# First version of a hand-synchronised five-engine kernel for gated cross-attention (32 heads) and a top-2 routed low-rank feed-forward, with split float32r products

A Trainium2 kernel in raw Bass, reviewed for correctness before it was run.

## The reference

~~~python
import numpy as np
import jax
import jax.numpy as jnp
def _softmax(x, axis=-1):
    return jax.nn.softmax(x, axis=axis)
def _gelu(x):
    return jax.nn.gelu(x, approximate=True)
def _silu(x):
    return jax.nn.silu(x)
def _sigmoid(x):
    return jax.nn.sigmoid(x)
def _layernorm(x, axis=-1, eps=1e-05):
    m = jnp.mean(x, axis=axis, keepdims=True)
    v = jnp.var(x, axis=axis, keepdims=True)
    return (x - m) / jnp.sqrt(v + eps)
def _scatter_add(tgt, idx, src, axis=0):
    return tgt.at[idx].add(src)
def _segment_sum(src, seg, n):
    return jax.ops.segment_sum(src, seg, n)
kernel_name = 'mk_flamingo_gated_d1_seqx_r8_360318'
def setup_inputs(seed: int=0):
    np.random.seed(seed)
    _w = jnp.asarray
    def _rec_inputs():
        import jax
        import jax.numpy as jnp
        _rk = jax.random.key(seed)
        x = 7.22e-05 + 1 * jax.random.normal(jax.random.fold_in(_rk, 1), (8, 128, 512), jnp.float32)
        _lenS = 128 - jax.random.randint(jax.random.fold_in(_rk, 7), (8,), 0, max(1, 128 // 4) + 1, jnp.int32)
        _lenS2 = 128 - jax.random.randint(jax.random.fold_in(_rk, 8), (8,), 0, max(1, 128 // 4) + 1, jnp.int32)
        _ctx_4096P = jax.random.normal(jax.random.fold_in(_rk, 11), (8, 16, 512), jnp.float32)
        _ctx_4096c = jax.random.dirichlet(jax.random.fold_in(_rk, 511), 0.3 * jnp.ones((16,), jnp.float32), (8, 128))
        _ctx_4096t = jnp.einsum('bsk,bkd->bsd', _ctx_4096c, _ctx_4096P)
        _ctx_4096t = _ctx_4096t * jax.lax.rsqrt(jnp.mean(jnp.square(_ctx_4096t)) + 1e-12) * 0.953939
        ctx_4096 = 4.13588e-05 + 0.999923 * (_ctx_4096t + 0.3 * jax.random.normal(jax.random.fold_in(_rk, 611), (8, 128, 512), jnp.float32))
        _validS = jnp.arange(128)[None, :] < _lenS[:, None]
        _validS2 = jnp.arange(128)[None, :] < _lenS2[:, None]
        _causal = jnp.tril(jnp.ones((128, 128), dtype=bool))
        mask_BxSxS2_bk0 = jnp.logical_not(jnp.broadcast_to(_validS2[:, None, :], (8, 128, 128)))
        _g = jax.random.normal(jax.random.fold_in(_rk, 9001), (2, 1), jnp.float32)
        _g = jnp.sign(_g) * jnp.maximum(jnp.abs(_g), 1.0) + (_g == 0) * 1.0
        g_xattn = _g[0]
        g_ffn = _g[1]
        return (x, ctx_4096, mask_BxSxS2_bk0, g_xattn, g_ffn)
    x, ctx_4096, mask_BxSxS2_bk0, g_xattn, g_ffn = _rec_inputs()
    def _L0_xattn_setup():
        import jax, jax.numpy as jnp
        import numpy as np
        B, LQ, LK, D, H, DH = (2, 128, 128, 512, 32, 128)
        EPS = 1e-05
        def _rmsnorm(x, weight):
            var = jnp.mean(jnp.square(x), axis=-1, keepdims=True)
            return x * jax.lax.rsqrt(var + EPS) * weight
        key = jax.random.key(seed)
        ks = jax.random.split(key, 8)
        scale = 0.02
        return {'hidden_states': jax.random.normal(ks[0], (B, LQ, D), jnp.float32), 'key_value_states': jax.random.normal(ks[1], (B, LK, D), jnp.float32), 'attention_mask': jax.random.randint(ks[2], (B, LQ, LK), 0, 2) > 0, 'position_bias': jax.random.normal(ks[3], (H, LQ, LK), jnp.float32), 'ln_weight': jnp.ones((D,), jnp.float32), 'w_q': jax.random.normal(ks[4], (H * DH, D), jnp.float32) * scale, 'w_k': jax.random.normal(ks[5], (H * DH, D), jnp.float32) * scale, 'w_v': jax.random.normal(ks[6], (H * DH, D), jnp.float32) * scale, 'w_out': jax.random.normal(ks[7], (D, H * DH), jnp.float32) * scale}
    _L0_xattn_all = _L0_xattn_setup()
    _L0_xattn_in = {k: v for k, v in _L0_xattn_all.items() if k in ('position_bias', 'ln_weight', 'w_q', 'w_k', 'w_v', 'w_out')}
    del _L0_xattn_all
    def _L0_ffn_setup():
        import jax, jax.numpy as jnp
        import numpy as np
        BATCH, TOK, DIM, OUT = (4, 256, 512, 512)
        E, R, TOP_K = (8, 16, 2)
        SCALING = 16.0 / R
        key = jax.random.key(seed)
        ks = jax.random.split(key, 6)
        return {'x': jax.random.normal(ks[0], (BATCH, TOK, DIM), dtype=jnp.float32), 'W_base': jax.random.normal(ks[1], (OUT, DIM), dtype=jnp.float32) / np.sqrt(DIM), 'b_base': jax.random.normal(ks[2], (OUT,), dtype=jnp.float32) * 0.01, 'W_gate': jax.random.normal(ks[3], (E, DIM), dtype=jnp.float32) * 0.01, 'A': jax.random.normal(ks[4], (E, R, DIM), dtype=jnp.float32) / np.sqrt(DIM), 'B': jax.random.normal(ks[5], (OUT, OUT // OUT * R * 0 + R), dtype=jnp.float32)[None].repeat(E, 0) * 0.0 + jax.random.normal(ks[5], (E, OUT, R), dtype=jnp.float32) * 0.02}
    _L0_ffn_all = _L0_ffn_setup()
    _L0_ffn_in = {k: v for k, v in _L0_ffn_all.items() if k in ('W_base', 'b_base', 'W_gate', 'A', 'B')}
    del _L0_ffn_all
    return {'x': x, 'ctx_4096': ctx_4096, 'mask_BxSxS2_bk0': mask_BxSxS2_bk0, 'g_xattn': g_xattn, 'g_ffn': g_ffn, 'L0_xattn_position_bias': _L0_xattn_in['position_bias'], 'L0_xattn_ln_weight': _L0_xattn_in['ln_weight'], 'L0_xattn_w_q': _L0_xattn_in['w_q'], 'L0_xattn_w_k': _L0_xattn_in['w_k'], 'L0_xattn_w_v': _L0_xattn_in['w_v'], 'L0_xattn_w_out': _L0_xattn_in['w_out'], 'L0_ffn_W_base': _L0_ffn_in['W_base'], 'L0_ffn_b_base': _L0_ffn_in['b_base'], 'L0_ffn_W_gate': _L0_ffn_in['W_gate'], 'L0_ffn_A': _L0_ffn_in['A'], 'L0_ffn_B': _L0_ffn_in['B']}
def reference(x, ctx_4096, mask_BxSxS2_bk0, g_xattn, g_ffn, L0_xattn_position_bias, L0_xattn_ln_weight, L0_xattn_w_q, L0_xattn_w_k, L0_xattn_w_v, L0_xattn_w_out, L0_ffn_W_base, L0_ffn_b_base, L0_ffn_W_gate, L0_ffn_A, L0_ffn_B):
    import jax
    import jax.numpy as jnp
    def _L0_xattn_ref(hidden_states, key_value_states, attention_mask, position_bias, ln_weight, w_q, w_k, w_v, w_out):
        import jax, jax.numpy as jnp
        import numpy as np
        B, LQ, LK, D, H, DH = (2, 128, 128, 512, 32, 128)
        EPS = 1e-05
        def _rmsnorm(x, weight):
            var = jnp.mean(jnp.square(x), axis=-1, keepdims=True)
            return x * jax.lax.rsqrt(var + EPS) * weight
        x = _rmsnorm(hidden_states, ln_weight)
        b, lq, _ = x.shape
        lk = key_value_states.shape[1]
        h_q = (x @ w_q.T).reshape(b, lq, H, DH)
        h_k = (key_value_states @ w_k.T).reshape(b, lk, H, DH)
        h_v = (key_value_states @ w_v.T).reshape(b, lk, H, DH)
        score = jnp.einsum('bqhd,bkhd->bhqk', h_q, h_k)
        score = score + position_bias[None]
        m = attention_mask[:, None]
        score = jnp.where(m, score, -jnp.inf)
        score = jax.nn.softmax(score, axis=-1)
        score = jnp.where(m, score, 0.0)
        attn = jnp.einsum('bhqk,bkhd->bqhd', score, h_v).reshape(b, lq, H * DH)
        out = attn @ w_out.T
        return hidden_states + out
    def _L0_ffn_ref(x, W_base, b_base, W_gate, A, B):
        import jax, jax.numpy as jnp
        import numpy as np
        BATCH, TOK, DIM, OUT = (4, 256, 512, 512)
        E, R, TOP_K = (8, 16, 2)
        SCALING = 16.0 / R
        result = jnp.einsum('bnd,od->bno', x, W_base) + b_base
        logits = jnp.einsum('bnd,ed->bne', x, W_gate)
        probs = jax.nn.softmax(logits.astype(jnp.float32), axis=-1)
        top_p, top_i = jax.lax.top_k(probs, TOP_K)
        top_p = top_p / jnp.sum(top_p, axis=-1, keepdims=True)
        top_p = top_p.astype(x.dtype)
        route_w = jnp.sum(jax.nn.one_hot(top_i, E, dtype=x.dtype) * top_p[..., None], axis=-2)
        h = jnp.einsum('bnd,erd->bner', x, A)
        hw = h * route_w[..., None]
        delta = jnp.einsum('bner,eor->bno', hw, B)
        return result + delta * SCALING
    x = x + jnp.tanh(g_xattn[0]) * _L0_xattn_ref(_layernorm(x, axis=-1), ctx_4096, mask_BxSxS2_bk0, L0_xattn_position_bias, L0_xattn_ln_weight, L0_xattn_w_q, L0_xattn_w_k, L0_xattn_w_v, L0_xattn_w_out)
    x = x + jnp.tanh(g_ffn[0]) * _L0_ffn_ref(_layernorm(x, axis=-1), L0_ffn_W_base, L0_ffn_b_base, L0_ffn_W_gate, L0_ffn_A, L0_ffn_B)
    return x
_drawn_inputs = setup_inputs
def setup_inputs(seed=0):
    import zlib
    import numpy as np
    out = dict(_drawn_inputs(seed))
    spreads = {'L0_xattn_ln_weight': (1.0, 0.558)}
    factors = {'L0_ffn_b_base': 8.0}
    for name, (base, spread) in spreads.items():
        noise = np.random.default_rng([zlib.crc32(name.encode()), seed]).standard_normal(out[name].shape)
        drawn = base * np.exp(spread * noise) if base else spread * noise
        out[name] = jnp.asarray(drawn.astype(out[name].dtype))
    for name, factor in factors.items():
        out[name] = (out[name] * factor).astype(out[name].dtype)
    return out
~~~

## The kernel

A first version; none has passed the check yet.

The kernel computes the whole layer in one program. It does layer norm and RMS norm, 32 heads of masked attention with position bias, an output projection accumulated in SBUF, then a second norm and a base projection plus top-2 routed low-rank experts. Large products use float32r operands split into a high and a low part, with three matmuls per product to keep near-fp32 accuracy. Heads are software-pipelined: step `h` projects and scores head `h + 1` while it finishes head `h`. The two `proj` banks are shared by the q/k, v and output projections under counted semaphores, and the middle heads run in a hardware loop.

~~~python
from contextlib import ExitStack
import concourse.bass as bass
from concourse import mybir
ALU = mybir.AluOpType
ACT = mybir.ActivationFunctionType
F32 = mybir.dt.float32
F32R = mybir.dt.float32r
U8 = mybir.dt.uint8
U32 = mybir.dt.uint32
AX_X = mybir.AxisListType.X
P = 128
B = 8
D = 512
C = D // P
H = 32
GH = 4
G = H // GH
T = B * P
HALF = B // 2
E = 8
R = 16
ER = E * R
AG = ER + E
EPS = 1e-5
MASKED = -1e30
LAST = H - 1
BANK = 512
def split_before(h):
    if isinstance(h, int) and h < 0:
        return 8
    if isinstance(h, int) and h > 28:
        return {29: 126, 30: 129, 31: 132, 32: 134}[h]
    return 4 * h + 10
def split_q(h):
    if isinstance(h, int) and h < 3:
        return 5 + 2 * h
    return 4 * h + 1
def stage_count(n):
    if isinstance(n, int) and n > 28:
        return {29: 1040, 30: 1072, 31: 1072}[n]
    return 32 * n + 128
def bias_count(h, parity):
    return 8 * h + (16 if parity == 0 else 8)
def program(nc, x, ctx, mask, gates, bias, ln_w, w_q, w_k, w_v, w_o, w_base, b_base, w_ag, w_b, out):
    with ExitStack() as stack:
        def sb(name, shape, dt=F32):
            return stack.enter_context(nc.sbuf_tensor(name, shape, dt))
        def pb(name):
            return stack.enter_context(nc.psum_tensor(name, [P, BANK], F32))
        def sem(name):
            return stack.enter_context(nc.semaphore(name))
        xT_hi, xT_lo = sb("xT_hi", [P, C, T], F32R), sb("xT_lo", [P, C, T], F32R)
        ctxT_hi, ctxT_lo = sb("ctxT_hi", [P, C, T], F32R), sb("ctxT_lo", [P, C, T], F32R)
        acc = sb("acc", [P, B, D])
        wq_hi, wq_lo = sb("wq_hi", [P, 2, C, P], F32R), sb("wq_lo", [P, 2, C, P], F32R)
        wk_hi, wk_lo = sb("wk_hi", [P, 2, C, P], F32R), sb("wk_lo", [P, 2, C, P], F32R)
        wv_hi, wv_lo = sb("wv_hi", [P, C, GH * P], F32R), sb("wv_lo", [P, C, GH * P], F32R)
        wo_hi, wo_lo = sb("wo_hi", [P, 2, D], F32R), sb("wo_lo", [P, 2, D], F32R)
        ag_hi, ag_lo = sb("ag_hi", [P, C, AG], F32R), sb("ag_lo", [P, C, AG], F32R)
        stage = sb("stage", [P, 2, 4, D])
        qT, kT = sb("qT", [P, T]), sb("kT", [P, T])
        v = sb("v", [P, B, GH * P])
        probs, probsT = sb("probs", [P, B, P]), sb("probsT", [P, B, P])
        attn_hi, attn_lo = sb("attn_hi", [P, 2, T], F32R), sb("attn_lo", [P, 2, T], F32R)
        pos_bias = sb("pos_bias", [P, 2, P])
        mask8 = sb("mask8", [P, B, P], U8)
        mask_bias, full_bias = sb("mask_bias", [P, B, P]), sb("full_bias", [P, B, P])
        row_any = sb("row_any", [P, B])
        neg_max, sums, sums_inv, prob_scale = (sb(n, [P, B]) for n in ("neg_max", "sums", "sums_inv", "prob_scale"))
        ident = sb("ident", [P, P])
        ln_w_sb = sb("ln_w_sb", [P, C])
        gates_sb, gates_tanh = sb("gates_sb", [P, 2]), sb("gates_tanh", [P, 2])
        b_base_sb = sb("b_base_sb", [P, D])
        half_neg = sb("half_neg", [P, B])
        experts = sb("experts", [P, E])
        stats, moments = sb("stats", [P, B, 6]), sb("moments", [P, B, 2])
        var_eps, rstd, rms_in, rms_inv, x_scale = (
            sb(n, [P, B]) for n in ("var_eps", "rstd", "rms_in", "rms_inv", "x_scale"))
        logits, top8, top_i = sb("logits", [P, 2, E]), sb("top8", [P, 2, 8]), sb("top_i", [P, 2, 8], U32)
        top_f = sb("top_f", [P, 2, 2])
        gap, ratio, ratio1, w_first, w_second = (
            sb(n, [P, 2]) for n in ("gap", "ratio", "ratio1", "w_first", "w_second"))
        route1, route2, route = (sb(n, [P, 2, E]) for n in ("route1", "route2", "route"))
        hw = sb("hw", [P, 2, ER])
        hwT_hi, hwT_lo = sb("hwT_hi", [P, 2, P], F32R), sb("hwT_lo", [P, 2, P], F32R)
        wb_hi = wq_hi[:, 0, :, :].rearrange("p c n -> p (c n)")
        wb_lo = wq_lo[:, 0, :, :].rearrange("p c n -> p (c n)")
        ag_raw = stage[:, 1, 2:4, :].rearrange("p a n -> p (a n)")[:, 0:C * AG]
        x_norm = [probs[:, 0:4, :], probs[:, 4:8, :], probsT[:, 0:4, :], probsT[:, 4:8, :]]
        ctx_raw = [v[:, b, :].rearrange("p (c t) -> p c t", c=C) for b in range(B)]
        proj = [pb("proj0"), pb("proj1")]
        score = [pb("score0"), pb("score1")]
        turned = [pb("turned0"), pb("turned1")]
        attended = [pb("attended0"), pb("attended1")]
        stage_loaded = [sem("stage_loaded0"), sem("stage_loaded1")]
        bias_loaded = [sem("bias_loaded0"), sem("bias_loaded1")]
        ctx_loaded = [sem(f"ctx_loaded{i}") for i in range(4)]
        x_loaded = [sem("x_loaded0"), sem("x_loaded1")]
        small_loaded = sem("small_loaded")
        out_stored = sem("out_stored")
        hi_made, lo_made = sem("hi_made"), sem("lo_made")
        ident_made, consts_made, mask_made, mask_chain = (
            sem(n) for n in ("ident_made", "consts_made", "mask_made", "mask_chain"))
        ctx_hi_made, ctx_lo_made = sem("ctx_hi_made"), sem("ctx_lo_made")
        ln_chain, ln_pow = sem("ln_chain"), sem("ln_pow")
        x_normed, x_turned, x_hi_made, x_lo_made = (
            sem(n) for n in ("x_normed", "x_turned", "x_hi_made", "x_lo_made"))
        h_made, tanh_made = sem("h_made"), sem("tanh_made")
        qk_projected, qk_copied = sem("qk_projected"), sem("qk_copied")
        v_projected, v_copied = sem("v_projected"), sem("v_copied")
        bias_made = sem("bias_made")
        scores_made, scores_biased, max_made = sem("scores_made"), sem("scores_biased"), sem("max_made")
        exp_made, sums_inverted, scale_made = sem("exp_made"), sem("sums_inverted"), sem("scale_made")
        probs_scaled, probs_turned, probsT_copied = (
            sem(n) for n in ("probs_scaled", "probs_turned", "probsT_copied"))
        attn_made, attn_hi_made, attn_lo_made = sem("attn_made"), sem("attn_hi_made"), sem("attn_lo_made")
        out_projected, out_added = sem("out_projected"), sem("out_added")
        x1_made, f_chain, f_var, f_pow = sem("x1_made"), sem("f_chain"), sem("f_var"), sem("f_pow")
        y_made, y_turned, y_hi_made, y_lo_made = (
            sem(n) for n in ("y_made", "y_turned", "y_hi_made", "y_lo_made"))
        ag_projected, base_projected = sem("ag_projected"), sem("base_projected")
        gap_made, ratio_made, hw_made, hw_turned = (
            sem(n) for n in ("gap_made", "ratio_made", "hw_made", "hw_turned"))
        hw_hi_made, hw_lo_made, delta_added = sem("hw_hi_made"), sem("hw_lo_made"), sem("delta_added")
        out_made = sem("out_made")
        def run_steps(eng, step):
            for h in range(GH):
                step(h, h % GH)
            with eng.Fori(1, G - 1) as g:
                for j in range(GH):
                    step(g * GH + j, j)
            for h in range(H - GH, H):
                step(h, h % GH)
        def is_last(h):
            return isinstance(h, int) and h == LAST
        def is_first(h):
            return isinstance(h, int) and h == 0
        def pieces(h, j):
            raw = [stage[:, j % 2, i, :] for i in range(4)]
            four = [r.rearrange("p (c n) -> p c n", c=C) for r in raw]
            p = j % 2
            found = []
            if not (isinstance(h, int) and h < 0):
                found += [(wo_hi[:, p, :], wo_lo[:, p, :], raw[0]),
                          (wv_hi[:, j, :], wv_lo[:, j, :], raw[1])]
            if not isinstance(h, int) or h + 3 <= LAST:
                q = (j + 3) % 2
                found += [(wq_hi[:, q, :, :], wq_lo[:, q, :, :], four[2]),
                          (wk_hi[:, q, :, :], wk_lo[:, q, :, :], four[3])]
            elif h == 29:
                found.append((ag_hi[:, :, :], ag_lo[:, :, :], ag_raw.rearrange("p (c n) -> p c n", c=C)))
            elif h == 30:
                found.append((wb_hi, wb_lo, raw[2]))
            return found
        first_v = [(wv_hi[:, c, :], wv_lo[:, c, :], stage[:, 1, c, :]) for c in range(C)]
        first_qk = []
        for i in range(2):
            for k, (hi, lo) in enumerate(((wq_hi, wq_lo), (wk_hi, wk_lo))):
                raw = stage[:, 0, 2 * i + k, :].rearrange("p (c n) -> p c n", c=C)
                first_qk.append((hi[:, i, :, :], lo[:, i, :, :], raw))
        block = stack.enter_context(nc.Block())
        @block.sync
        def _(sp):
            for c in range(C):
                sp.dma_start(stage[:, 1, c, :], w_v[c, :, :]).then_inc(stage_loaded[1], 16)
            for i in range(4):
                sp.dma_start(v[:, 2 * i:2 * i + 2, :], ctx[:, 2 * i:2 * i + 2, :]).then_inc(ctx_loaded[i], 16)
            for i in range(2):
                sp.dma_start(acc[:, HALF * i:HALF * (i + 1), :],
                             x[HALF * i:HALF * (i + 1), :, :].rearrange("b p d -> p b d")).then_inc(x_loaded[i], 16)
            for i in range(2):
                sp.dma_start(stage[:, 0, 2 * i, :], w_q[i, :, :]).then_inc(stage_loaded[0], 16)
                sp.dma_start(stage[:, 0, 2 * i + 1, :], w_k[i, :, :]).then_inc(stage_loaded[0], 16)
            sp.dma_start(mask8[:, :, :], mask).then_inc(small_loaded, 16)
            sp.dma_start(ln_w_sb[:, :], ln_w).then_inc(small_loaded, 16)
            sp.dma_start(gates_sb[:, :], gates.partition_broadcast(P)).then_inc(small_loaded, 16)
            sp.dma_start(b_base_sb[:, :], b_base.partition_broadcast(P)).then_inc(small_loaded, 16)
            for i in range(2):
                sp.dma_start(pos_bias[:, i, :], bias[i, :, :]).then_inc(bias_loaded[i], 16)
            sp.wait_ge(lo_made, 4)
            sp.dma_start(stage[:, 1, 2, :], w_q[2, :, :]).then_inc(stage_loaded[1], 16)
            sp.dma_start(stage[:, 1, 3, :], w_k[2, :, :]).then_inc(stage_loaded[1], 16)
            def step(n, j):
                p = j % 2
                sp.wait_ge(lo_made, split_before(n - 1))
                sp.dma_start(stage[:, p, 0, :], w_o[n, :, :]).then_inc(stage_loaded[p], 16)
                wide = w_base[j, :, :] if isinstance(n, int) and n >= H - GH else w_v[n + GH, :, :]
                sp.dma_start(stage[:, p, 1, :], wide).then_inc(stage_loaded[p], 16)
                if not isinstance(n, int) or n + 3 <= LAST:
                    sp.dma_start(stage[:, p, 2, :], w_q[n + 3, :, :]).then_inc(stage_loaded[p], 16)
                    sp.dma_start(stage[:, p, 3, :], w_k[n + 3, :, :]).then_inc(stage_loaded[p], 16)
                elif n == 29:
                    sp.dma_start(ag_raw, w_ag).then_inc(stage_loaded[p], 16)
                elif n == 30:
                    sp.dma_start(stage[:, p, 2, :], w_b).then_inc(stage_loaded[p], 16)
                if not isinstance(n, int) or n + 2 <= LAST:
                    sp.wait_ge(bias_made, n + 1)
                    sp.dma_start(pos_bias[:, p, :], bias[n + 2, :, :]).then_inc(bias_loaded[p], 16)
            run_steps(sp, step)
            for i, n in ((0, 31), (1, 32)):
                sp.wait_ge(lo_made, split_before(n))
                sp.dma_start(stage[:, i, :, :],
                             x[HALF * i:HALF * (i + 1), :, :].rearrange("b p d -> p b d")
                             ).then_inc(stage_loaded[i], 16)
            for t in range(B):
                sp.wait_ge(out_made, t + 1)
                sp.dma_start(out[t, :, :], acc[:, t, :]).then_inc(out_stored, 16)
            sp.wait_ge(out_stored, 16 * B)
        @block.gpsimd
        def _(pool):
            pool.memset(ident[:, :], 0.0).then_inc(ident_made, 1)
            pool.memset(half_neg[:, :], -0.5).then_inc(consts_made, 1)
            for e in range(E):
                pool.memset(experts[:, e:e + 1], float(e)).then_inc(consts_made, 1)
            pool.wait_ge(ident_made, 1)
            pool.affine_select(out=ident[:, :], in_=ident[:, :], compare_op=ALU.not_equal, fill=1.0,
                               base=0, pattern=[[-1, P]], channel_multiplier=1).then_inc(ident_made, 1)
            pool.wait_ge(consts_made, 1 + E)
            def make_lo(piece, n):
                hi, lo, raw = piece
                pool.wait_ge(hi_made, n)
                pool.tensor_tensor(lo, raw, hi.bitcast(F32), ALU.subtract).then_inc(lo_made, 1)
            for i, piece in enumerate(first_v):
                make_lo(piece, 1 + i)
            for half in range(2):
                a, b = HALF * half, HALF * (half + 1)
                pool.wait_ge(ln_chain, 4 * half + 1)
                pool.tensor_tensor(rstd[:, a:b], var_eps[:, a:b], half_neg[:, a:b], ALU.pow).then_inc(ln_pow, 1)
                pool.wait_ge(ln_chain, 4 * half + 4)
                pool.tensor_tensor(rms_inv[:, a:b], rms_in[:, a:b], half_neg[:, a:b], ALU.pow).then_inc(ln_pow, 1)
            for i, piece in enumerate(first_qk):
                make_lo(piece, 5 + i)
            def add_bias(h, j):
                p = j % 2
                pool.wait_ge(bias_loaded[p], bias_count(h, p))
                if is_first(h):
                    pool.wait_ge(mask_made, 2)
                else:
                    pool.wait_ge(scores_biased, 2 * h)
                pool.tensor_tensor(full_bias[:, :, :], mask_bias[:, :, :],
                                   pos_bias[:, p, :].unsqueeze(1).broadcast_to([P, B, P]),
                                   ALU.add).then_inc(bias_made, 1)
            add_bias(0, 0)
            def step(h, j):
                found = pieces(h, j)
                n = split_before(h)
                early = 0 if isinstance(h, int) and h < 0 else 2
                for i in range(early):
                    make_lo(found[i], n + 1 + i)
                if not is_last(h):
                    for half in range(2):
                        a, b = HALF * half, HALF * (half + 1)
                        pool.wait_ge(scale_made, 2 * (h + 1) + half + 1)
                        pool.tensor_tensor(probs[:, a:b, :], probs[:, a:b, :],
                                           prob_scale[:, a:b].unsqueeze(2).broadcast_to([P, HALF, P]),
                                           ALU.mult).then_inc(probs_scaled, 1)
                if not isinstance(h, int) or h + 2 <= LAST:
                    add_bias(h + 2, j)
                for i in range(early, len(found)):
                    make_lo(found[i], n + 1 + i)
            step(-1, 3)
            run_steps(pool, step)
            for t in range(B):
                pool.wait_ge(f_var, t + 1)
                pool.tensor_tensor(rstd[:, t:t + 1], var_eps[:, t:t + 1], half_neg[:, t:t + 1],
                                   ALU.pow).then_inc(f_pow, 1)
        @block.scalar
        def _(act):
            def make_hi(piece):
                hi, _, raw = piece
                act.activation(hi, raw, ACT.Copy).then_inc(hi_made, 1)
            def copy_v(g, t):
                act.wait_ge(v_projected, B * g + t + 1)
                if not (isinstance(g, int) and g == 0):
                    act.wait_ge(attn_made, 2 * (GH * g - 1) + t // HALF + 1)
                act.activation(v[:, t, :], proj[t % 2][:, :], ACT.Copy).then_inc(v_copied, 1)
            act.wait_ge(stage_loaded[1], 16 * C)
            for piece in first_v:
                make_hi(piece)
            for b in range(B):
                act.wait_ge(ctx_loaded[b // 2], 16)
                act.activation(ctxT_hi[:, :, b * P:(b + 1) * P], ctx_raw[b], ACT.Copy).then_inc(ctx_hi_made, 1)
            act.wait_ge(stage_loaded[0], 16 * C)
            for piece in first_qk:
                make_hi(piece)
            act.wait_ge(small_loaded, 16 * 4)
            act.activation(gates_tanh[:, :], gates_sb[:, :], ACT.Tanh).then_inc(tanh_made, 1)
            for t in range(HALF):
                copy_v(0, t)
            for t in range(HALF, B):
                copy_v(0, t)
                for b in (2 * (t - HALF), 2 * (t - HALF) + 1):
                    act.wait_ge(x_turned, b + 1)
                    for c in range(C):
                        ins = act.activation(xT_hi[:, c, b * P:(b + 1) * P], turned[b % 2][:, c * P:(c + 1) * P],
                                             ACT.Identity, scale=ln_w_sb[:, c:c + 1])
                    ins.then_inc(x_hi_made, 1)
            def copy_qk(h):
                for k, dst in enumerate((qT, kT)):
                    for half in range(2):
                        act.wait_ge(qk_projected, 4 * h + 2 * k + half + 1)
                        if not is_first(h):
                            act.wait_ge(scores_made, 2 * (h - 1) + half + 1)
                        act.activation(dst[:, half * BANK:(half + 1) * BANK], proj[half][:, :],
                                       ACT.Copy).then_inc(qk_copied, 1)
            def step(h, j):
                found = pieces(h, j)
                before = isinstance(h, int) and h < 0
                act.wait_ge(stage_loaded[j % 2], stage_count(h))
                if not before:
                    if j % 2 == 0 and not is_first(h):
                        act.wait_ge(out_projected, 4 * h)
                    make_hi(found[0])
                    if j == 0:
                        act.wait_ge(v_projected, 2 * h + B)
                    make_hi(found[1])
                if not is_last(h):
                    copy_qk(h + 1)
                if not before:
                    for half in range(2):
                        act.wait_ge(probs_turned, 2 * h + half + 1)
                        if not is_first(h):
                            act.wait_ge(attn_made, 2 * (h - 1) + half + 1)
                        act.activation(probsT[:, HALF * half:HALF * (half + 1), :], turned[half][:, :],
                                       ACT.Copy).then_inc(probsT_copied, 1)
                    for half in range(2):
                        act.wait_ge(attn_made, 2 * h + half + 1)
                        if j % 2 == 0 and half == 0 and not is_first(h):
                            act.wait_ge(out_projected, 4 * h)
                        act.activation(attn_hi[:, j % 2, half * BANK:(half + 1) * BANK], attended[half][:, :],
                                       ACT.Copy).then_inc(attn_hi_made, 1)
                if not is_last(h):
                    for half in range(2):
                        act.wait_ge(max_made, 2 * (h + 1) + half + 1)
                        for b in range(HALF * half, HALF * (half + 1)):
                            ins = act.activation(probs[:, b, :], probs[:, b, :], ACT.Exp, bias=neg_max[:, b:b + 1],
                                                 scale=1.0, accum_out=sums[:, b:b + 1])
                        ins.then_inc(exp_made, 1)
                for piece in found[0 if before else 2:]:
                    make_hi(piece)
                if j == GH - 1 and not before and not is_last(h):
                    for t in range(B):
                        copy_v_next(h, t)
            def copy_v_next(h, t):
                act.wait_ge(v_projected, 2 * (h + 1) + t + 1)
                act.wait_ge(attn_made, 2 * h + t // HALF + 1)
                act.activation(v[:, t, :], proj[t % 2][:, :], ACT.Copy).then_inc(v_copied, 1)
            step(-1, 3)
            run_steps(act, step)
            for t in range(B + 1):
                if t < B:
                    act.wait_ge(y_turned, t + 1)
                    if t >= 2:
                        act.wait_ge(base_projected, t - 1)
                    act.activation(xT_hi[:, :, (t % 2) * P:(t % 2 + 1) * P],
                                   score[t % 2][:, :].rearrange("p (c t) -> p c t", c=C),
                                   ACT.Copy).then_inc(y_hi_made, 1)
                if t >= 1:
                    u = t - 1
                    act.wait_ge(gap_made, u + 1)
                    act.activation(ratio[:, u % 2:u % 2 + 1], gap[:, u % 2:u % 2 + 1], ACT.Exp).then_inc(ratio_made, 1)
                    act.wait_ge(hw_turned, u + 1)
                    if u >= 2:
                        act.wait_ge(delta_added, u - 1)
                    act.activation(hwT_hi[:, u % 2, :], attended[u % 2][:, 0:P], ACT.Copy).then_inc(hw_hi_made, 1)
        @block.vector
        def _(dve):
            dve.wait_ge(small_loaded, 16 * 4)
            dve.tensor_scalar(mask_bias[:, :, :], mask8[:, :, :], -MASKED, MASKED, ALU.mult, ALU.add).then_inc(mask_made, 1)
            dve.tensor_reduce(row_any[:, :], mask8[:, :, :], AX_X, ALU.max).then_inc(mask_made, 1)
            for b in range(B):
                dve.wait_ge(ctx_hi_made, b + 1)
                at = slice(b * P, (b + 1) * P)
                dve.tensor_tensor(ctxT_lo[:, :, at], ctx_raw[b], ctxT_hi[:, :, at].bitcast(F32),
                                  ALU.subtract).then_inc(ctx_lo_made, 1)
            def norm_x(half):
                a, b = HALF * half, HALF * (half + 1)
                dve.wait_ge(x_loaded[half], 16)
                for t in range(a, b):
                    dve.bn_stats(stats[:, t, :], acc[:, t, :]).then_inc(f_chain, 1)
                dve.wait_ge(f_chain, 2 * b - HALF)
                for t in range(a, b):
                    dve.bn_aggr(moments[:, t, :], stats[:, t, :]).then_inc(f_chain, 1)
                dve.wait_ge(f_chain, 2 * b)
                mean, var = moments[:, a:b, 0], moments[:, a:b, 1]
                dve.tensor_scalar(var_eps[:, a:b], var, EPS, None, ALU.add).then_inc(ln_chain, 1)
                dve.wait_ge(ln_pow, 2 * half + 1)
                dve.tensor_tensor(rms_in[:, a:b], var, rstd[:, a:b], ALU.mult).then_inc(ln_chain, 1)
                dve.wait_ge(ln_chain, 4 * half + 2)
                dve.tensor_tensor(rms_in[:, a:b], rms_in[:, a:b], rstd[:, a:b], ALU.mult).then_inc(ln_chain, 1)
                dve.wait_ge(ln_chain, 4 * half + 3)
                dve.tensor_scalar(rms_in[:, a:b], rms_in[:, a:b], EPS, None, ALU.add).then_inc(ln_chain, 1)
                dve.wait_ge(ln_pow, 2 * half + 2)
                dve.tensor_tensor(x_scale[:, a:b], rstd[:, a:b], rms_inv[:, a:b], ALU.mult).then_inc(mask_chain, 1)
                dve.wait_ge(mask_chain, half + 1)
                for t in range(a, b):
                    if half:
                        dve.wait_ge(x_turned, t - HALF + 1)
                    dve.tensor_scalar(x_norm[t % HALF], acc[:, t, :].rearrange("p (c n) -> p c n", c=C),
                                      moments[:, t, 0:1], x_scale[:, t:t + 1],
                                      ALU.subtract, ALU.mult).then_inc(x_normed, 1)
                dve.wait_ge(x_normed, b)
                for t in range(a, b):
                    dve.tensor_scalar(acc[:, t, :], acc[:, t, :], moments[:, t, 0:1], rstd[:, t:t + 1],
                                      ALU.subtract, ALU.mult).then_inc(h_made, 1)
            def x_lo(t):
                dve.wait_ge(x_hi_made, t + 1)
                for c in range(C):
                    at = slice(t * P, (t + 1) * P)
                    ins = dve.scalar_tensor_tensor(out=xT_lo[:, c, at], in0=turned[t % 2][:, c * P:(c + 1) * P],
                                                   scalar=ln_w_sb[:, c:c + 1], in1=xT_hi[:, c, at].bitcast(F32),
                                                   op0=ALU.mult, op1=ALU.subtract)
                ins.then_inc(x_lo_made, 1)
            norm_x(0)
            for t in range(2):
                x_lo(t)
            x_lo(2)
            x_lo(3)
            norm_x(1)
            for t in range(HALF, B):
                x_lo(t)
            def bias_and_max(h, j):
                for half in range(2):
                    a, b = HALF * half, HALF * (half + 1)
                    dve.wait_ge(scores_made, 2 * h + half + 1)
                    dve.wait_ge(bias_made, h + 1)
                    if not is_first(h):
                        dve.wait_ge(probs_turned, 2 * (h - 1) + half + 1)
                    dve.tensor_tensor(probs[:, a:b, :], score[half][:, :].rearrange("p (b k) -> p b k", b=HALF),
                                      full_bias[:, a:b, :], ALU.add).then_inc(scores_biased, 1)
                    dve.wait_ge(scores_biased, 2 * h + half + 1)
                    dve.tensor_reduce(neg_max[:, a:b], probs[:, a:b, :], AX_X, ALU.max,
                                      negate=True).then_inc(max_made, 1)
            def prob_scales(h, half):
                a, b = HALF * half, HALF * (half + 1)
                dve.wait_ge(exp_made, 2 * h + half + 1)
                dve.reciprocal(sums_inv[:, a:b], sums[:, a:b]).then_inc(sums_inverted, 1)
                dve.wait_ge(sums_inverted, 2 * h + half + 1)
                dve.tensor_tensor(prob_scale[:, a:b], sums_inv[:, a:b], row_any[:, a:b], ALU.mult).then_inc(scale_made, 1)
            def add_out(h, t):
                dve.wait_ge(out_projected, 4 * (h - 1) + t + 1)
                dve.tensor_tensor(acc[:, t, :], proj[t % 2][:, :], acc[:, t, :], ALU.add).then_inc(out_added, 1)
            def step(h, j):
                before = isinstance(h, int) and h < 0
                if not is_last(h):
                    bias_and_max(h + 1, j)
                if not before:
                    for half in range(2):
                        dve.wait_ge(attn_hi_made, 2 * h + half + 1)
                        at = slice(half * BANK, (half + 1) * BANK)
                        dve.tensor_tensor(attn_lo[:, j % 2, at], attended[half][:, :],
                                          attn_hi[:, j % 2, at].bitcast(F32), ALU.subtract).then_inc(attn_lo_made, 1)
                if j % 2 == 1 and not before:
                    if not (isinstance(h, int) and h == 1):
                        dve.wait_ge(out_added, 4 * (h - 1))
                    if j == GH - 1 and not is_last(h):
                        prob_scales(h + 1, 0)
                        prob_scales(h + 1, 1)
                        for t in range(B):
                            add_out(h, t)
                    else:
                        for t in range(B):
                            add_out(h, t)
                            if t in (1, 3) and not is_last(h):
                                prob_scales(h + 1, t // 2)
                            if is_last(h):
                                norm_y_begin(t)
                elif not is_last(h):
                    prob_scales(h + 1, 0)
                    prob_scales(h + 1, 1)
            def norm_y_begin(t):
                x1 = stage[:, t // HALF, t % HALF, :]
                dve.wait_ge(stage_loaded[t // HALF], 1088)
                dve.wait_ge(out_added, 4 * (LAST - 1) + t + 1)
                dve.scalar_tensor_tensor(out=x1, in0=acc[:, t, :], scalar=gates_tanh[:, 0:1], in1=x1,
                                         op0=ALU.mult, op1=ALU.add).then_inc(x1_made, 1)
                n = 2 * B + 2 * t
                dve.wait_ge(x1_made, t + 1)
                dve.bn_stats(stats[:, t, :], x1).then_inc(f_chain, 1)
                dve.wait_ge(f_chain, n + 1)
                dve.bn_aggr(moments[:, t, :], stats[:, t, :]).then_inc(f_chain, 1)
                dve.wait_ge(f_chain, n + 2)
                dve.tensor_scalar(var_eps[:, t:t + 1], moments[:, t, 1:2], EPS, None, ALU.add).then_inc(f_var, 1)
            dve.wait_ge(tanh_made, 1)
            step(-1, 3)
            run_steps(dve, step)
            def norm_y(t):
                dve.wait_ge(f_pow, t + 1)
                x1 = stage[:, t // HALF, t % HALF, :]
                dve.tensor_scalar(acc[:, t, :], x1, moments[:, t, 0:1], rstd[:, t:t + 1],
                                  ALU.subtract, ALU.mult).then_inc(y_made, 1)
            def y_lo(t):
                dve.wait_ge(y_hi_made, t + 1)
                at = slice((t % 2) * P, (t % 2 + 1) * P)
                dve.tensor_tensor(xT_lo[:, :, at], score[t % 2][:, :].rearrange("p (c t) -> p c t", c=C),
                                  xT_hi[:, :, at].bitcast(F32), ALU.subtract).then_inc(y_lo_made, 1)
            route_steps = [0]
            def after(ins):
                route_steps[0] += 1
                ins.then_inc(ln_chain, 1)
                dve.wait_ge(ln_chain, 2 * 4 + route_steps[0])
            def route_tile(t):
                p = t % 2
                one = slice(p, p + 1)
                dve.wait_ge(ag_projected, t + 1)
                after(dve.tensor_copy(logits[:, p, :], turned[p][:, ER:AG]))
                after(dve.max(top8[:, p, :], logits[:, p, :]))
                dve.tensor_tensor(gap[:, one], top8[:, p, 1:2], top8[:, p, 0:1], ALU.subtract).then_inc(gap_made, 1)
                after(dve.max_index(top_i[:, p, :], top8[:, p, :], logits[:, p, :]))
                after(dve.tensor_copy(top_f[:, p, :], top_i[:, p, 0:2]))
                dve.wait_ge(ratio_made, t + 1)
                after(dve.tensor_scalar(ratio1[:, one], ratio[:, one], 1.0, None, ALU.add))
                after(dve.reciprocal(w_first[:, one], ratio1[:, one]))
                after(dve.tensor_tensor(w_second[:, one], ratio[:, one], w_first[:, one], ALU.mult))
                dve.tensor_scalar(route1[:, p, :], experts[:, :], top_f[:, p, 0:1], w_first[:, one],
                                  ALU.is_equal, ALU.mult)
                after(dve.tensor_scalar(route2[:, p, :], experts[:, :], top_f[:, p, 1:2], w_second[:, one],
                                        ALU.is_equal, ALU.mult))
                after(dve.tensor_tensor(route[:, p, :], route1[:, p, :], route2[:, p, :], ALU.add))
                dve.tensor_tensor(hw[:, p, :].rearrange("p (e r) -> p e r", e=E),
                                  turned[p][:, 0:ER].rearrange("p (e r) -> p e r", e=E),
                                  route[:, p, :].unsqueeze(2).broadcast_to([P, E, R]), ALU.mult).then_inc(hw_made, 1)
            def hw_lo(t):
                dve.wait_ge(hw_hi_made, t + 1)
                dve.tensor_tensor(hwT_lo[:, t % 2, :], attended[t % 2][:, 0:P], hwT_hi[:, t % 2, :].bitcast(F32),
                                  ALU.subtract).then_inc(hw_lo_made, 1)
            def finish(t):
                dve.wait_ge(delta_added, t + 1)
                after(dve.tensor_tensor(acc[:, t, :], proj[t % 2][:, :], b_base_sb[:, :], ALU.add))
                dve.scalar_tensor_tensor(out=acc[:, t, :], in0=acc[:, t, :], scalar=gates_tanh[:, 1:2],
                                         in1=stage[:, t // HALF, t % HALF, :], op0=ALU.mult,
                                         op1=ALU.add).then_inc(out_made, 1)
            norm_y(0)
            for t in range(B + 1):
                if t + 1 < B:
                    norm_y(t + 1)
                if t < B:
                    y_lo(t)
                if t >= 1:
                    route_tile(t - 1)
                    hw_lo(t - 1)
                    finish(t - 1)
        @block.tensor
        def _(pe):
            def product(to, left, right, start=True, stop=True):
                n = len(left)
                for i, ((lh, ll), (rh, rl)) in enumerate(zip(left, right)):
                    pe.matmul(to, lh, rh, start=(start and i == 0), stop=False)
                    pe.matmul(to, lh, rl, start=False, stop=False)
                    ins = pe.matmul(to, ll, rh, start=False, stop=(stop and i == n - 1))
                return ins
            def chunks(hi, lo):
                return [(hi[:, c, :], lo[:, c, :]) for c in range(C)]
            def project_v(t):
                at = slice(t * P, (t + 1) * P)
                product(proj[t % 2][:, :], chunks(ctxT_hi[:, :, at], ctxT_lo[:, :, at]),
                        chunks(wv_hi, wv_lo)).then_inc(v_projected, 1)
            def turn_x(t):
                pe.wait_ge(x_normed, t + 1)
                if t >= 2:
                    pe.wait_ge(x_lo_made, t - 1)
                for c in range(C):
                    ins = pe.transpose(turned[t % 2][:, c * P:(c + 1) * P], x_norm[t % HALF][:, c, :], ident[:, :])
                ins.then_inc(x_turned, 1)
            pe.wait_ge(ident_made, 2)
            pe.wait_ge(lo_made, C)
            for t in range(B):
                pe.wait_ge(ctx_lo_made, t + 1)
                if t >= 2:
                    pe.wait_ge(v_copied, t - 1)
                project_v(t)
                if t >= HALF:
                    turn_x(2 * (t - HALF))
                    turn_x(2 * (t - HALF) + 1)
            def project_qk(h, j):
                p = (j + 1) % 2
                for k, (w_hi, w_lo, x_hi, x_lo) in enumerate(((wq_hi, wq_lo, xT_hi, xT_lo),
                                                              (wk_hi, wk_lo, ctxT_hi, ctxT_lo))):
                    pe.wait_ge(lo_made, split_q(h) + k)
                    for half in range(2):
                        if k == 1:
                            pe.wait_ge(qk_copied, 4 * h + half + 1)
                        elif is_first(h):
                            pe.wait_ge(x_lo_made, HALF * (half + 1))
                            pe.wait_ge(v_copied, B - 1 + half)
                        elif p == 0:
                            pe.wait_ge(out_added, 4 * (h - 2) + B - 1 + half)
                        else:
                            pe.wait_ge(qk_copied, 4 * (h - 1) + 3 + half)
                        at = slice(half * BANK, (half + 1) * BANK)
                        product(proj[half][:, :], chunks(w_hi[:, p, :, :], w_lo[:, p, :, :]),
                                chunks(x_hi[:, :, at], x_lo[:, :, at])).then_inc(qk_projected, 1)
            def make_scores(h):
                for half in range(2):
                    pe.wait_ge(qk_copied, 4 * h + 3 + half)
                    if not is_first(h):
                        pe.wait_ge(scores_biased, 2 * (h - 1) + half + 1)
                    for b in range(HALF * half, HALF * (half + 1)):
                        at = slice(b * P, (b + 1) * P)
                        ins = pe.matmul(score[half][:, (b % HALF) * P:(b % HALF + 1) * P], qT[:, at], kT[:, at],
                                        start=True, stop=True)
                    ins.then_inc(scores_made, 1)
            def turn_probs(h):
                for half in range(2):
                    pe.wait_ge(probs_scaled, 2 * h + half + 1)
                    if not is_first(h):
                        pe.wait_ge(probsT_copied, 2 * (h - 1) + half + 1)
                    for b in range(HALF * half, HALF * (half + 1)):
                        ins = pe.transpose(turned[half][:, (b % HALF) * P:(b % HALF + 1) * P], probs[:, b, :],
                                           ident[:, :])
                    ins.then_inc(probs_turned, 1)
            def attend(h, j):
                for half in range(2):
                    pe.wait_ge(probsT_copied, 2 * h + half + 1)
                    if j == 0:
                        pe.wait_ge(v_copied, 2 * h + HALF * (half + 1))
                    if not is_first(h):
                        pe.wait_ge(attn_lo_made, 2 * (h - 1) + half + 1)
                    for b in range(HALF * half, HALF * (half + 1)):
                        ins = pe.matmul(attended[half][:, (b % HALF) * P:(b % HALF + 1) * P],
                                        v[:, b, j * P:(j + 1) * P], probsT[:, b, :], start=True, stop=True)
                    ins.then_inc(attn_made, 1)
            def project_out(h, j):
                pe.wait_ge(lo_made, split_before(h) + 1)
                for t in range(B):
                    if t % HALF == 0:
                        pe.wait_ge(attn_lo_made, 2 * h + t // HALF + 1)
                    if t >= 2:
                        pe.wait_ge(out_added, 4 * (h - 1) + t - 1)
                    elif is_last(h):
                        pass
                    elif j == GH - 1:
                        pe.wait_ge(v_copied, 2 * (h + 1) + B - 1 + t)
                    else:
                        pe.wait_ge(qk_copied, 4 * (h + 1) + 3 + t)
                    at = slice(t * P, (t + 1) * P)
                    product(proj[t % 2][:, :], [(attn_hi[:, i, at], attn_lo[:, i, at]) for i in range(2)],
                            [(wo_hi[:, i, :], wo_lo[:, i, :]) for i in range(2)]).then_inc(out_projected, 1)
            def step(h, j):
                before = isinstance(h, int) and h < 0
                if not is_last(h):
                    project_qk(h + 1, j)
                if not before:
                    turn_probs(h)
                if not is_last(h):
                    make_scores(h + 1)
                if not before:
                    attend(h, j)
                    if j == GH - 1 and not is_last(h):
                        pe.wait_ge(lo_made, split_before(h) + 2)
                        for t in range(B):
                            if t < 2:
                                pe.wait_ge(qk_copied, 4 * (h + 1) + 3 + t)
                            else:
                                pe.wait_ge(v_copied, 2 * (h + 1) + t - 1)
                            project_v(t)
                    if j % 2 == 1:
                        project_out(h, j)
            step(-1, 3)
            run_steps(pe, step)
            def turn_y(t):
                pe.wait_ge(y_made, t + 1)
                if t >= 2:
                    pe.wait_ge(y_lo_made, t - 1)
                for c in range(C):
                    ins = pe.transpose(score[t % 2][:, c * P:(c + 1) * P], acc[:, t, c * P:(c + 1) * P], ident[:, :])
                ins.then_inc(y_turned, 1)
            def project_y(t):
                at = slice((t % 2) * P, (t % 2 + 1) * P)
                y = chunks(xT_hi[:, :, at], xT_lo[:, :, at])
                pe.wait_ge(y_lo_made, t + 1)
                if t >= 2:
                    pe.wait_ge(hw_made, t - 1)
                product(turned[t % 2][:, 0:AG], y, chunks(ag_hi, ag_lo)).then_inc(ag_projected, 1)
                if t >= 2:
                    pe.wait_ge(out_made, t - 1)
                else:
                    pe.wait_ge(out_added, 4 * (LAST - 1) + B - 1 + t)
                product(proj[t % 2][:, :], y, chunks(wv_hi, wv_lo), stop=False).then_inc(base_projected, 1)
            def add_delta(t):
                pe.wait_ge(hw_made, t + 1)
                if t >= 2:
                    pe.wait_ge(hw_lo_made, t - 1)
                pe.transpose(attended[t % 2][:, 0:P], hw[:, t % 2, :], ident[:, :]).then_inc(hw_turned, 1)
                pe.wait_ge(hw_lo_made, t + 1)
                product(proj[t % 2][:, :], [(hwT_hi[:, t % 2, :], hwT_lo[:, t % 2, :])], [(wb_hi, wb_lo)],
                        start=False).then_inc(delta_added, 1)
            pe.wait_ge(lo_made, split_before(H))
            turn_y(0)
            for t in range(B + 1):
                if t + 1 < B:
                    turn_y(t + 1)
                if t < B:
                    project_y(t)
                if t >= 1:
                    add_delta(t - 1)
def kernel(x, ctx_4096, mask_BxSxS2_bk0, g_xattn, g_ffn, L0_xattn_position_bias, L0_xattn_ln_weight, L0_xattn_w_q,
           L0_xattn_w_k, L0_xattn_w_v, L0_xattn_w_out, L0_ffn_W_base, L0_ffn_b_base, L0_ffn_W_gate, L0_ffn_A,
           L0_ffn_B):
    import numpy as np
    import concourse.bacc as bacc
    from concourse.bass_utils import run_bass_kernel_spmd
    def by_head(w):
        return np.asarray(w).reshape(H, P, C, P).transpose(0, 3, 2, 1).reshape(H, P, D)
    ag = np.concatenate([np.asarray(L0_ffn_A).reshape(ER, D), np.asarray(L0_ffn_W_gate)], axis=0)
    laid = {
        "x": x,
        "ctx": np.asarray(ctx_4096).reshape(B, P, C, P).transpose(3, 0, 2, 1).reshape(P, B, D),
        "mask": np.asarray(mask_BxSxS2_bk0).transpose(1, 0, 2).view(np.uint8),
        "gates": np.concatenate([np.asarray(g_xattn), np.asarray(g_ffn)]),
        "bias": L0_xattn_position_bias,
        "ln_w": np.asarray(L0_xattn_ln_weight).reshape(C, P).T,
        "w_q": by_head(L0_xattn_w_q),
        "w_k": by_head(L0_xattn_w_k),
        "w_v": np.asarray(L0_xattn_w_v).reshape(G, GH * P, C, P).transpose(0, 2, 3, 1).reshape(G * C, P, GH * P),
        "w_o": np.asarray(L0_xattn_w_out).T.reshape(H, P, D),
        "w_base": np.asarray(L0_ffn_W_base).T.reshape(C, P, D),
        "b_base": L0_ffn_b_base,
        "w_ag": ag.reshape(AG, C, P).transpose(2, 1, 0).reshape(P, C * AG),
        "w_b": np.asarray(L0_ffn_B).transpose(0, 2, 1).reshape(ER, D),
    }
    nc = bacc.Bacc("TRN2", target_bir_lowering=False, num_devices=1)
    arrays, args = {}, []
    for name, a in laid.items():
        a = np.ascontiguousarray(a)
        arrays[f"in_{name}"] = a
        args.append(nc.dram_tensor(f"in_{name}", a.shape, mybir.dt.from_np(a.dtype), kind="ExternalInput").ap())
    args.append(nc.dram_tensor("out_dram", (B, P, D), F32, kind="ExternalOutput").ap())
    program(nc, *args)
    r = run_bass_kernel_spmd(nc, [arrays], core_ids=[0])
    return r.results[0]["out_dram"]
~~~

## The check

The check is the build for the chip, then a run in the instruction-level simulator with its race detector on. The run must end, and the outputs must be finite and agree with the reference within bounds. The ways it can end:

A. it passes
B. a data race: two accesses to the same memory (SBUF, PSUM or DRAM) that nothing orders, a PSUM bank conflict among them
C. a semaphore race: a wait that different increments can meet, or an increment or clear that is not ordered with a wait and can change what the wait sees
D. deadlock or hang: instructions wait on each other for ever, whether the build finds the cycle, the simulator stops, or the run times out
E. NaN or inf turns up in an output or on the way
F. wrong values: finite, but they differ from the reference by more than the check allows
G. a read of memory that was never written or still holds another tile's data, or an access out of bounds
H. the build refuses the kernel: no space, an operand or instruction that the hardware rules do not allow, or a check of the builder such as low-precision accumulation
I. the chip stops the program with an error

## The review, before the run

**Space.** The SBUF tensors sum to about 205 KiB per partition, under the roughly 208 KiB usable. PSUM is exactly eight one-bank tensors. About 65 semaphores are used.

**Stage loads.** `stage_loaded[1]` runs 64, 96, 160, 224 and so on, matching `32 * n + 128`. The tail gives 1040 and 1072, then 1088 after the x reload. `stage_loaded[0]` gives 64, 128, 192, then 1024, 1072, 1088. Each reload waits for `lo_made` to reach `split_before(n - 1)`, when the slot's last reader is done. Safe.

**Splits.** `lo_made` is 8 after the first pieces and 10 after step -1. It then gains four per step, with 126, 129, 132 and 134 at the tail. `split_q` gives 5, 7, 9, 13, matching the order of the pieces. `hi_made` keeps the same order.

**Weight reuse.** ACT overwrites a wq/wk slot only after `copy_qk(h + 1)` has waited for all four `qk_projected`. `wv` waits `2 * h + B` and `wo` waits `out_projected` 4h. All hold.

**Bias and mask.** `bias_count` gives 16, 16, 32, 32. `full_bias` is rewritten only after `scores_biased` 2h. A fully masked row gets equal values of -1e30 and is zeroed by `row_any`, as in the reference.

**Startup.** ctx parked in `v` is read before `copy_v` overwrites it, through `ctx_lo_made` and then `v_projected`. `x_norm` in `probs`/`probsT` is released through `x_turned`, and later through `scores_made`. Pool's two `pow` rounds need nothing that follows them on Pool. `f_chain` and `ln_chain` counts agree. Step -1 and step 0 run through.

**Layouts.** `by_head`, `w_v`, `w_o`, `w_ag` and `w_b` match their matmul operands. Packed single-matmul groups in one bank with `start=True` do no harm, since the PSUM page says the flag clears written-bits and not data.

**The `proj` banks: the place of least trust.** In PE's `step(h, j)` the order is `project_qk(h + 1, j)`, `turn_probs(h)`, `make_scores(h + 1)`, `attend(h, j)`, perhaps `project_v`, then `project_out(h, j)` for odd `j`. `project_out` agrees with that order: its first two tiles wait `qk_copied, 4 * (h + 1) + 3 + t`, or `v_copied` when `j` is 3, except in the last head, where they wait for neither.

`project_qk` assumes another order. For an even head after 0 it runs `elif p == 0: pe.wait_ge(out_added, 4 * (h - 2) + B - 1 + half)`. Tracing the calls:
- Step 0 calls `project_qk(1, 0)` with `p` = 1. It waits `qk_copied` 3 and 4, which are met.
- Step 1 calls `project_qk(2, 1)` with `p` = 0. It waits `out_added` ≥ 7.

Only `add_out` increments `out_added`. Its first increment needs `out_projected` ≥ 1, which comes from `project_out(1)`. That call stands later in the same PE step, behind this wait. `out_added` is therefore 0 and PE cannot pass.

The other engines follow:
- DVE enters step 1 at `bias_and_max(2)`, wanting `scores_made` 5. The count is 4.
- ACT stops in `copy_qk(2)`, wanting `qk_projected` 9. The count is 8.
- Pool makes two more low parts (`lo_made` 16), then wants `scale_made` 5.
- SP stops before step 3's loads, wanting `lo_made` 18.

No engine can free another.

The odd branch is wrong too. Head 3 is projected in step 2, right after `project_out(1)`, yet waits only `qk_copied` 11 and 12. The last `add_out` reads of `proj` would be unordered with it. The run stops before that point.

**Could something fail earlier?** The remaining doubts are operand rules such as `pow` on Pool and float32r outputs, and a missed ordering at startup. None was found.

A 1%, B 4%, C 1%, D 86%, E 1%, F 1%, G 1%, H 5%, I 0%.

Forecast: D

## The result

The version deadlocked.

~~~text
DeadlockException: Deadlock detected!
simulate(): machine quiescent with 42 timeline(s) still parked — deadlock:
  core 0 I-1536: parked on SemWait { wait: SyncWait { sync_type: semaphore, id: 133, ant_name: Some("scores_made"), wait_mode: sem_ge_imm, wait_value: Some(5), wait_reg: None }, receive_overhead_ns: 11 }
  core 0 I-2616: parked on DeviceAcquire { device: Engine { engine: PE, component: WAIT_STAGE }, role: OTHER, parts: DeviceParts { mask: 65535, mode: 0 } }
  core 0 I-2616: parked on SemWait { wait: SyncWait { sync_type: semaphore, id: 146, ant_name: Some("out_added"), wait_mode: sem_ge_imm, wait_value: Some(7), wait_reg: None }, receive_overhead_ns: 29 }
  core 0 I-2617: parked on DeviceAcquire { device: Engine { engine: PE, component: WAIT_STAGE }, role: OTHER, parts: DeviceParts { mask: 65535, mode: 0 } }
  core 0 I-2618: parked on DeviceAcquire { device: Engine { engine: PE, component: WAIT_STAGE }, role: OTHER, parts: DeviceParts { mask: 65535, mode: 0 } }
  core 0 I-2619: parked on DeviceAcquire { device: Engine { engine: PE, component: WAIT_STAGE }, role: OTHER, parts: DeviceParts { mask: 65535, mode: 0 } }
  core 0 I-2620: parked on DeviceAcquire { device: Engine { engine: PE, component: WAIT_STAGE }, role: OTHER, parts: DeviceParts { mask: 65535, mode: 0 } }
  core 0 I-2621: parked on DeviceAcquire { device: Engine { engine: PE, component: WAIT_STAGE }, role: OTHER, parts: DeviceParts { mask: 65535, mode: 0 } }
  core 0 I-2622: parked on DeviceAcquire { device: Engine { engine: PE, component: WAIT_STAGE }, role: OTHER, parts: DeviceParts { mask: 65535, mode: 0 } }
  core 0 I-2623: parked on DeviceAcquire { device: Engine { engine: PE, component: WAIT_STAGE }, role: OTHER, parts: DeviceParts { mask: 65535, mode: 0 } }
  core 0 I-2632: parked on DeviceAcquire { device: Engine { engine: PE, component: WAIT_STAGE }, role: OTHER, parts: DeviceParts { mask: 6553
~~~

## The repair

A later version passed the same check. Against the failing version:

~~~diff
--- before.py
+++ after.py
@@ -583,8 +583,8 @@
                         elif is_first(h):
                             pe.wait_ge(x_lo_made, HALF * (half + 1))
                             pe.wait_ge(v_copied, B - 1 + half)
-                        elif p == 0:
-                            pe.wait_ge(out_added, 4 * (h - 2) + B - 1 + half)
+                        elif p == 1 and not (isinstance(h, int) and h == 1):
+                            pe.wait_ge(out_added, 4 * (h - 3) + B - 1 + half)
                         else:
                             pe.wait_ge(qk_copied, 4 * (h - 1) + 3 + half)
                         at = slice(half * BANK, (half + 1) * BANK)
~~~

## Why

The fault is one branch of `project_qk`:

`elif p == 0:`
`pe.wait_ge(out_added, 4 * (h - 2) + B - 1 + half)`

First, the code order. PE's `step(h, j)` calls `project_qk(h + 1, j)` first, then `turn_probs(h)`, `make_scores(h + 1)`, `attend(h, j)`, and for odd `j` calls `project_out(h, j)` last. In step 1 the waiter, `project_qk(2, 1)`, is therefore at the top. The matmuls that must feed the wait, `project_out(1, 1)`, are at the bottom of the same in-order stream.

The arithmetic:
- `project_qk(2, 1)` has `p = (j + 1) % 2` = 0 and waits for `out_added` ≥ 4·0 + 7 + 0 = 7.
- Only `add_out` increments `out_added`. Its first call waits `out_projected` ≥ 1.
- `out_projected` is incremented only in `project_out`. Steps -1 and 0 do not call it, so `out_added` is 0.

The total after `project_out(h - 1)` and its eight adds is 4h. The branch asks for 4h - 1 and 4h. It asks for the projection of the step it opens, which cannot have been issued yet.

This accounts for the message. Among the waits on `out_added`, the value 7 belongs only to head 2, half 0, so the `out_added` line is this wait. The entries from I-2617 on, parked on PE's `WAIT_STAGE`, are consistent with instructions queued behind it. Heads 0 and 1 bring `scores_made` to 4, and DVE opens step 1 with `bias_and_max(2)`, which wants 5, the other value printed. By the code, ACT stops in `copy_qk(2)` at `qk_projected` 9, Pool at `scale_made` 5 and SP at `lo_made` 18. The printed list is cut off and does not show these.

The repair changes two lines. `elif p == 1 and not (isinstance(h, int) and h == 1):` does two things.
- Even heads now take the `else` branch and wait only for `qk_copied`. PE has already waited for those values in `make_scores(h - 1)`, so the wait is met. It is also enough: the step before is even and runs neither `project_out` nor `project_v`, so the last readers of `proj` were the q/k copies. This removes the cycle.
- Odd heads from 3 on now wait for `out_added`. Head 3 is projected in step 2, directly after `project_out(1)`.

The new value `4 * (h - 3) + B - 1 + half` shifts the old formula by one head. For head 3 it gives 7 and 8: tile 6, the last user of `proj[0]`, and tile 7, the last of `proj[1]`. For head 5 it gives 15 and 16, after `project_out(3)`. Head 1 is exempt: no output projection comes before it, and the formula would give -1 and 0.

This is a cure. Dropping the old branch alone would have ended the hang, but odd heads would then wait only for `qk_copied`, values already reached before the projection began. The matmuls of head 3 could overwrite `proj` while DVE still reads it (not run). The repair makes both changes at once, so no run shows that race by itself. No changed line is unrelated to the fault.

## On a chip

The same wait would hang a chip: PE's matmuls run in program order, and the only instructions that increment `out_added`, the adds in `add_out`, wait for matmuls of `project_out` that stand behind this wait, so the count stays at 0. This rests on the code, on the Trainium skill's "TensorE: Matmul & The Clock Gate" for the order of matmuls, and on its "Debugging Trainium Hangs", which lists an unsatisfiable set of semaphore waits among the causes of a hang; no chip run is shown.

## The review in hindsight

The review was right, and named the two semaphore values in the printed part of the message: `out_added` 7 and `scores_made` 5. The deciding step was to write out the order of calls in PE's `step` and then evaluate the parity branch for heads 1 and 2. That showed `project_qk(2, 1)` standing ahead of `project_out(1, 1)`, with the count still at 0.

It also compared two users of the `proj` banks. `project_out` carried waits that fit the order of calls, while `project_qk` carried waits for another order. From this it saw that the odd branch lacked the wait which the even branch wrongly held, and the repair moves the wait to exactly that place. The overlap on the odd heads remains an inference from the code, since the failing run stopped before head 3 and the repaired one orders it.

It left some doubt over `pow` on Pool and the float32r outputs. The later version keeps both and passed.

## What to carry to other kernels

In a software-pipelined kernel with hand-written semaphores, write down each engine's call order for the first few steps, and check that no increment a wait needs depends, through any engine, on work that stands behind that wait in its own stream. A branch on parity deserves two or three real head numbers: here an offset of one step turned the needed wait into a cycle on one parity and left the bank unguarded on the other. When a misplaced wait causes a hang, find the reuse it was meant to guard and move it there with its count worked out again, because deleting it may leave that reuse unordered.
